# A change to a kernel

A Trainium2 kernel in raw Bass. Each change is traced through the code before it is run; then its result is given, and at the end why.

## The inputs

The reference program's inputs, by name, type and shape:

~~~text
x: float32 [16, 128, 256]
ctx_1024: float32 [16, 128, 256]
L0_attn_Wqkv: float32 [768, 256]
L0_attn_bqkv: float32 [768]
L0_attn_gq: float32 [256]
L0_attn_gk: float32 [256]
L0_attn_Wout: float32 [256, 256]
L0_attn_bout: float32 [256]
L0_attn_gout: float32 [256]
L0_xattn_Wq: float32 [256, 256]
L0_xattn_Wk: float32 [256, 256]
L0_xattn_Wv: float32 [256, 256]
L0_xattn_Wproj: float32 [256, 256]
L0_ffn_attention_mask: float32 [4, 1, 1024, 1024]
L0_ffn_position_ids: int32 [4, 1024]
L0_ffn_router_w: float32 [256, 1]
L0_ffn_router_b: float32 [1]
L0_ffn_wq: float32 [256, 256]
L0_ffn_wk: float32 [256, 256]
L0_ffn_wv: float32 [256, 256]
L0_ffn_wo: float32 [256, 256]
L0_ffn_w1: float32 [256, 1024]
L0_ffn_w2: float32 [1024, 256]
L0_ffn_ln1: float32 [256]
L0_ffn_ln2: float32 [256]
L1_attn_w_qkv: float32 [256, 768]
L1_attn_b_qkv: float32 [768]
L1_attn_w_proj: float32 [256, 256]
L1_attn_b_proj: float32 [256]
L1_xattn_Wq: float32 [256, 256]
L1_xattn_Wk: float32 [256, 256]
L1_xattn_Wv: float32 [256, 256]
L1_xattn_Wo: float32 [256, 256]
L1_xattn_bo: float32 [256]
L1_ffn_router_w: float32 [16, 256]
L1_ffn_bias: float32 [16]
L1_ffn_gate_w: float32 [16, 256, 256]
L1_ffn_up_w: float32 [16, 256, 256]
L1_ffn_down_w: float32 [16, 256, 256]
L1_ffn_sh_gate_w: float32 [256, 512]
L1_ffn_sh_up_w: float32 [256, 512]
L1_ffn_sh_down_w: float32 [512, 256]
~~~

## The kernel

This version passes the check below. Parts that the changes do not touch are left out, as marked.

~~~python
from contextlib import ExitStack
import numpy as np
import concourse.bass as bass
from concourse import mybir
from concourse.alu_op_type import AluOpType as ALU
F32 = mybir.dt.float32
F32R = mybir.dt.float32r
BF16 = mybir.dt.bfloat16
I32 = mybir.dt.int32
ACT = mybir.ActivationFunctionType
AX = mybir.AxisListType
P = 128
B = 16
D = 256
KC = D // P
H = 16
HD = D // H
# ... lines 18 to 20 left out
SCALE = HD ** -0.5
# ... lines 22 to 25 left out
TSEQ = 8
# ... lines 27 to 30 left out
XW = D + 2
# ... lines 32 to 45 left out
NEG = -1e30
# ... lines 47 to 50 left out
def layout(*fields):
    at, where = 0, {}
    for name, width in fields:
        where[name] = slice(at, at + width)
        at += width
    return where, at
# ... lines 57 to 59 left out
ROWS, N_ROWS = layout(("bqkv", 3 * D), ("gq", D), ("gk", D), ("bout", D), ("gout", D), ("ln1", D),
                      ("ln2", D), ("bv", D), ("bproj", D), ("bo", D), ("router_b", 1), ("ebias", E))
COLS, N_COLS = layout(("bqk", 2 * KC), ("router_w", KC))
def constants():
# ... lines 64 to 67 left out
    c[:, CONST["causal"]] = np.where(j <= p, 0.0, NEG)
# ... lines 69 to 85 left out
class Turn:
    def __init__(self, b, p, half):
        self.b, self.p, self.half = b, p, half
        self.peeled = isinstance(b, int)
def turn(b):
    return Turn(b, b % 2, b // 2)
class Step:
    def __init__(self, sem, n, round=0, turns=B):
        self.sem, self.n, self.round, self.turns = sem, n, round, turns
    def again(self, round):
        return Step(self.sem, self.n, round, self.turns)
    def at(self, t, k, back=0):
        return self.n * (t.b + self.turns * self.round - back) + k
    def end(self):
        return self.n * self.turns * (self.round + 1)
def wait(eng, step, t, k, back=0):
    if t.peeled and t.b + step.turns * step.round < back:
        return
    eng.wait_ge(step.sem, step.at(t, k, back))
def wait_end(eng, step):
    eng.wait_ge(step.sem, step.end())
def pipelined(eng, stages, start=0, stop=B, peel=0):
    deepest = max(lag for _, lag in stages)
    first = start + max(deepest + deepest % 2 + 2, peel)
    def iteration(i):
        for stage, lag in stages:
            if start <= i - lag < stop:
                stage(turn(i - lag))
    for i in range(start, first):
        iteration(i)
    with eng.Fori(first // 2, stop // 2) as j:
        for u in (0, 1):
            for stage, lag in stages:
                b = u - lag
                stage(Turn(2 * j + b, b % 2, j + b // 2))
    for i in range(stop, stop + deepest):
        iteration(i)
def chained(eng, rounds):
    deepest = max(lag for _, lag in rounds[0])
    first = deepest + deepest % 2 + 2
    def iteration(i):
        for k, (_, lag) in enumerate(rounds[0]):
            b = i - lag
            if 0 <= b < B * len(rounds):
                rounds[b // B][k][0](turn(b % B))
    for n, stages in enumerate(rounds):
        for i in range(first):
            iteration(B * n + i)
        with eng.Fori(first // 2, B // 2) as j:
            for u in (0, 1):
                for stage, lag in stages:
                    b = u - lag
# ... lines 138 to 143 stand in the diff
        def sb(name, shape, dt=F32):
            return ctx.enter_context(nc.sbuf_tensor(name, shape, dt))
        def sem(name):
# ... lines 147 to 149 left out
        bank = [ctx.enter_context(nc.psum_tensor(f"bank{i}", [P, 512], F32)) for i in range(8)]
        X = sb("X", [P, B, XW])
        const = sb("const", [P, N_CONST])
        rows = sb("rows", [P, N_ROWS])
        cols = sb("cols", [P, N_COLS])
# ... lines 155 to 179 left out
        class Carve:
            def __init__(self, at):
                self.at = at
            def __call__(self, *shape):
                n = int(np.prod(shape))
                self.at += self.at % 2
                view = arena[:, self.at:self.at + n]
                self.at += n
                assert self.at <= ARENA, self.at
# ... lines 189 to 193 left out
        A = Carve(0)
# ... lines 195 to 215 left out
        b_wq = A(KC, D)
        b_wk = A(KC, D)
        b_wv = A(KC, D)
        b_wp = A(KC, D)
        b_A = A(KC, D)
        b_B = A(KC, D)
# ... lines 222 to 233 left out
        c_mask = A(4, P)
        c_posi = A(4)
        c_rw = A(KC, P)
        c_ET = A(B, P)
        c_proc = A(TILES, D)
        weights_end = A.at
        A = Carve(0)
# ... lines 241 to 264 left out
        c_x1 = [A(D) for _ in range(TILES)]
        A = Carve(weights_end)
        c_kexp = A(H, S)
        c_S = [A(H, S) for _ in range(TILES)]
# ... lines 269 to 275 stand in the diff
        d_qT = [A(KC, P) for _ in range(2)]
        d_kT = [A(KC, P) for _ in range(2)]
        d_kexp = [A(H, P) for _ in range(2)]
        d_v = [A(H, HV) for _ in range(2)]
# ... lines 280 to 288 left out
        assert A.at <= PLAIN
        A = Carve(0)
# ... lines 291 to 307 left out
        assert A.at <= PLAIN
# ... lines 309 to 315 left out
        l_bw = sem("l_bw")
        l_cw = sem("l_cw")
# ... lines 318 to 331 left out
        a_vb = step("a_vb", 1)
# ... lines 333 to 351 left out
        b_fold = step("b_fold", 2, 1)
        b_folded = step("b_folded", 2, 1)
        b_qp = step("b_qp", 1)
# ... lines 355 to 364 left out
        c_prep = sem("c_prep")
        c_wp = step("c_wp", 1)
# ... lines 367 to 384 left out
        def tile_major(first, last):
            def at(k, g):
                if first <= k <= last:
                    return TILES * first + (last - first + 1) * g + (k - first) + 1
                return stage_at(k, g)
            return at
# ... lines 391 to 427 left out
        f_wlc = step("f_wlc", 1, NE)
        f_ahc = step("f_ahc", 2, MT)
        f_alc = step("f_alc", 2, MT)
# ... lines 431 to 436 stand in the diff
            eng.sem_inc(held, 1)
        @block.sync
        def _(sp):
# ... lines 440 to 456 left out
            load_x(turn(0))
            sp.dma_start(const[:], a["const"]).then_inc(l_const, 16)
            load_x(turn(1))
            load_x(turn(2))
            sp.dma_start(X[:, :, 0:D], a["x"].rearrange("b p d -> p b d")).then_inc(l_x, 16)
            load_x(turn(3))
            sp.dma_start(b_wq, a["b_wq"]).then_inc(l_bw, 16)
            sp.dma_start(b_wk, a["b_wk"]).then_inc(l_bw, 16)
            sp.dma_start(b_wv, a["b_wv"]).then_inc(l_bw, 16)
            sp.dma_start(b_wp, a["b_wp"]).then_inc(l_bw, 16)
            load_x(turn(4))
            sp.dma_start(c_wqkv, a["c_wqkv"]).then_inc(l_cw, 16)
            sp.dma_start(c_wo, a["c_wo"]).then_inc(l_cw, 16)
            load_x(turn(5))
            sp.dma_start(c_w1, a["c_w1"]).then_inc(l_cw, 16)
            load_x(turn(6))
            sp.dma_start(c_w2, a["c_w2"]).then_inc(l_cw, 16)
            load_x(turn(7))
            sp.dma_start(c_mask, a["mask"]).then_inc(l_cw, 16)
            sp.dma_start(c_posi.bitcast(I32), a["pos"]).then_inc(l_cw, 16)
            with sp.Fori(4, B // 2) as j:
                for u in (0, 1):
                    load_x(Turn(2 * j + u, u, j))
            load_ctx_b(turn(0))
            load_ctx_b(turn(1))
            with sp.Fori(1, B // 2) as j:
                for u in (0, 1):
                    load_ctx_b(Turn(2 * j + u, u, j))
# ... lines 485 to 488 left out
            load_ctx_e(turn(0))
            load_ctx_e(turn(1))
            with sp.Fori(1, B // 2) as j:
                for u in (0, 1):
                    load_ctx_e(Turn(2 * j + u, u, j))
            sp.dma_start(f_ws[0], a["f_w"][0]).then_inc(l_ew[0], 16)
            sp.wait_ge(normed.sem, normed.again(E_).end())
            sp.dma_start(f_ws[1], a["f_w"][1]).then_inc(l_ew[1], 16)
            with sp.Fori(1, NE // 2) as j:
# ... lines 498 to 500 left out
            for b in range(B):
                sp.wait_ge(normed.sem, normed.again(F_).at(turn(b), 1))
# ... lines 503 to 506 left out
        def _(pool):
            def copy_x(round, before):
                step_ = copied.again(XT[round])
                def stage(t):
                    wait(pool, normed.again(before), t, 1)
                    wait(pool, turned.again(XT[round]), t, 1, back=2)
                    pool.tensor_copy(xs[t.p][:], X[:, t.b, 0:D]).then_inc(step_.sem, 1)
                return stage
            def ln_power(round):
                st, rs, nd = stats.again(round), rstd.again(round), normed.again(round)
                def stage(t):
                    wait(pool, st, t, 2)
                    wait(pool, nd, t, 1, back=2)
                    pool.tensor_tensor(lr[t.p][:, 0:1], mv[t.p][:, 1:2], c("ln_eps"), ALU.add).then_inc(rs.sem, 1)
                    wait(pool, rs, t, 1)
                    pool.tensor_tensor(lr[t.p][:, 1:2], lr[t.p][:, 0:1], c("half")[:, 0:1], ALU.pow).then_inc(rs.sem, 1)
                return stage
            pool.wait_ge(l_const, 16)
            def a_swap_(t):
# ... lines 526 to 534 left out
            def a_turn_(t):
# ... lines 536 to 538 left out
            def a_rms_(t):
# ... lines 540 to 543 left out
                pool.tensor_tensor(a_r[t.p], a_ms[t.p], c("half"), ALU.pow).then_inc(a_rms.sem, 1)
            def a_orms_(t):
                wait(pool, a_osq, t, 1)
                wait(pool, a_y, t, 1, back=2)
# ... lines 548 to 559 stand in the diff
                    pool.tensor_scalar(c_st[g][0:S, 1 + k:2 + k], c_st[g][0:S, k:k + 1], FFN_EPS, None,
                                       ALU.add).then_inc(c_pool, 1)
                    pool.wait_ge(c_pool, 2 * (k // 2 * TILES + g) + 1)
                    pool.tensor_tensor(c_st[g][0:S, 4 + k:5 + k], c_st[g][0:S, 1 + k:2 + k], c("half", S)[:, 0:1],
# ... lines 564 to 568 left out
            pipelined(pool, [(c_ets_, 0), (ln_power(C_), 3)])
            rounds = []
            for n, round in enumerate((D_, E_)):
                def d_kx_(t, n=n):
                    kx = d_kx.again(n)
                    wait(pool, d_sp.again(n), t, NQ, back=2)
                    for k in range(KC):
                        wait(pool, d_qkc.again(n), t, k + 1)
                        pool.tensor_tensor(d_kexp[t.p][:, k * HH:(k + 1) * HH, :],
                                           d_kT[t.p][:, k:k + 1, :].to_broadcast([P, HH, P]),
                                           c("heads").unsqueeze(2).to_broadcast([P, HH, P]),
                                           ALU.mult).then_inc(kx.sem, 1)
                def d_xb_(t, n=n, round=round):
# ... lines 582 to 584 left out
                    pool.tensor_tensor(d_xb[t.p], X[:, t.b, 0:D], row("bproj" if n == 0 else "bo"),
                                       ALU.add).then_inc(d_xbc.sem, 1)
                rounds.append([(ln_power(round), 4), (copy_x(round, round - 1), 0), (d_xb_, 3), (d_kx_, 1)])
# ... lines 588 to 600 left out
            def f_low(j, last=False):
                for i in range(2 * G):
                    f_al_(Turn(2 * G * j + i, i % 2, 0))
# ... lines 604 to 609 left out
            def f_power(g):
                for b in range(TG * g, TG * (g + 1)):
                    ln_power(F_)(turn(b))
            f_wl_(0, 0)
            pipelined(pool, [(copy_x(F_, E_), 0)])
            f_low(0)
            with pool.Fori(1, NE // 2 - 1) as j:
# ... lines 617 to 620 left out
        def _(pe):
            def turn_x(round, free=None):
                tu = turned.again(XT[round])
                def stage(t):
                    wait(pe, copied.again(XT[round]), t, 1)
                    wait(pe, xt_done.again(XT[round]), t, 1, back=1)
                    if free is not None and t.peeled:
                        free(t)
                    for k in range(KC):
                        m = pe.transpose(bank[0][:, k * P:(k + 1) * P], xs[t.p][:, k * P:(k + 1) * P], ident)
                    m.then_inc(tu.sem, 1)
                return stage
            def product(o, lhs, rhs):
                n = len(lhs)
                for k in range(n):
                    m = pe.matmul(o, lhs[k], rhs[k], start=k == 0, stop=k == n - 1)
                return m
# ... lines 638 to 642 left out
            def a_qkp_(t):
                pe.wait_ge(l_inT[t.p], 16 * (t.half + 1))
                wait(pe, a_qkb, t, 1, back=1)
                product(bank[1][:, 0:2 * D], [inT[t.p][:, k, :] for k in range(KC)],
                        [a_w[:, k, 0:2 * D] for k in range(KC)]).then_inc(a_qkp.sem, 1)
            def a_vp_(t):
                wait(pe, a_vb, t, 1, back=1)
                product(bank[2][:, 0:D], [inT[t.p][:, k, :] for k in range(KC)],
                        [a_w[:, k, 2 * D:3 * D] for k in range(KC)]).then_inc(a_vp.sem, 1)
            def a_kv_(t):
# ... lines 653 to 656 left out
                wait(pe, a_vb, t, 1)
# ... lines 658 to 663 left out
            def a_nd_(t):
# ... lines 665 to 671 left out
            def a_atp_(t):
# ... lines 673 to 675 left out
            def a_op_(t):
                if t.peeled and t.b == 0:
                    pe.wait_ge(l_awo, 16)
                wait(pe, a_atc, t, 1)
# ... lines 680 to 693 stand in the diff
                if t.peeled and t.b == 0:
                    wait_end(pe, b_folded)
                for k in range(KC):
                    m = product(bank[1][:, k * P:(k + 1) * P], [b_A[:, j, k * P:(k + 1) * P] for j in range(KC)],
                                [xT[t.p][:, j, :] for j in range(KC)])
                m.then_inc(b_qp.sem, 1)
            def b_v_(t):
                pe.wait_ge(l_inT[t.p], 16 * (B // 2 + t.half + 1))
                wait(pe, b_vc, t, 1, back=1)
                product(bank[2][:, 0:D], [inT[t.p][:, k, :] for k in range(KC)],
                        [b_B[:, k, :] for k in range(KC)]).then_inc(b_vp.sem, 1)
            def b_s_(t):
# ... lines 706 to 710 left out
                product(bank[3][:, 0:P], [b_qT[t.p][:, k, :] for k in range(KC)],
                        [inT[t.p][:, k, :] for k in range(KC)]).then_inc(b_sp.sem, 1)
            def b_pT_(t):
# ... lines 714 to 718 left out
            def b_y_(t):
                wait(pe, b_pTc, t, 2)
                wait(pe, b_vc, t, 1)
                wait(pe, b_y, t, 1, back=1)
# ... lines 723 to 729 stand in the diff
                if t.peeled and t.b == 0:
                    pe.wait_ge(c_prep, 4)
# ... lines 732 to 738 stand in the diff
                    if first:
                        wait_end(pe, b_y)
                        wait_end(pe, a_ob)
                    m = 3 if not t.peeled else min(t.b, 3)
                    wait(pe, c_hot, t, 1)
                    wait(pe, c_Uc, t, 1, back=1)
                    pe.matmul(bank[3][:, 0:S], c_mask[:, m, :], c_E[t.p][:, 0:S], start=True, stop=True)\
                      .then_inc(c_Up.sem, 1)
                    wait(pe, c_ETc, t, 1, back=1)
                    pe.transpose(bank[5][0:S, 0:P], c_E[t.p][:, 0:S], ident).then_inc(c_ETp.sem, 1)
                    pe.matmul(bank[2 + 4 * g][0:S, 0:XW], c_E[t.p][:, 0:S], X[:, t.b, :],
                              start=first, stop=last).then_inc(c_gp.sem, 1)
                return stage
            def c_masks_(g):
                def stage(t):
                    first, last = t.peeled and t.b == TSEQ * g, t.peeled and t.b == TSEQ * (g + 1) - 1
                    wait(pe, c_Uc, t, 1)
                    pe.matmul(bank[4 + 3 * g][0:S, 0:S], c_U[t.p][:, 0:S], c_E[t.p][:, 0:S],
                              start=first, stop=last).then_inc(c_mp.sem, 1)
                return stage
            for g in range(TILES):
                pipelined(pe, [(c_masks_(g), 2), (c_gather_(g), 1)], TSEQ * g, TSEQ * (g + 1), peel=4)
            pe.wait_ge(l_cw, 96)
            tiles = [(g, turn(g)) for g in range(TILES)]
            for g, t in tiles:
                pe.wait_ge(c_dve, dve_at(1, g))
                if g == 0:
                    wait_end(pe, xt_done.again(XT[C_]))
# ... lines 767 to 770 left out
            for g, t in tiles:
# ... lines 772 to 777 left out
                product(bank[2 + g][0:S, 0:2 * D], lhs, [c_wqkv[:, k, 0:2 * D] for k in range(KC)])\
                    .then_inc(c_pe, 1)
            for g, t in tiles:
                lhs = [c_hT[:, k, g * S:(g + 1) * S] for k in range(KC)]
                product(bank[4 + g][0:S, 0:D], lhs, [c_wqkv[:, k, 2 * D:3 * D] for k in range(KC)])\
# ... lines 783 to 819 left out
            for g, t in tiles:
                pe.wait_ge(c_act, act_at(6, g))
                product(bank[4 * g + 2][0:S, 0:D], [c_oT[g][:, k, :] for k in range(KC)],
# ... lines 823 to 830 left out
            for q in range(FC // 2):
                o = bank[(0, 1, 4, 5)[q]]
                for i in range(2):
                    f = 2 * q + i
                    m = product(o[:, i * TILES * S:(i + 1) * TILES * S],
# ... lines 836 to 839 left out
            for g, t in tiles:
                product(bank[4 * g + 2][0:S, 0:D], [c_gT[:, f, g * S:(g + 1) * S] for f in range(FC)],
                        [c_w2[:, f, :] for f in range(FC)]).then_inc(c_pe, 1)
            def c_scatter_(g):
                def stage(t):
                    wait(pe, c_etsc, t, 1)
                    wait(pe, c_y, t, 1, back=2)
                    if t.peeled and t.b == TSEQ * g:
                        pe.wait_ge(c_dve, dve_at(14, 1))
                    pe.matmul(bank[t.p][:, 0:D], c_ets[t.p][0:S], c_proc[0:S, g, :], start=True, stop=True)\
                      .then_inc(c_sp.sem, 1)
                return stage
            for g in range(TILES):
                pipelined(pe, [(c_scatter_(g), 0)], TSEQ * g, TSEQ * (g + 1), peel=2)
            rounds = []
            for n, round in enumerate((D_, E_)):
# ... lines 856 to 860 left out
                def d_turn_(t, n=n, round=round):
                    wait(pe, d_atc.again(n), t, 1, back=4)
                    turn_x(round, bank0_free)(t)
                def d_proj_(t, n=n, round=round, weight=weight):
# ... lines 865 to 871 left out
                    for k in range(KC):
                        product(bank[1][:, k * P:(k + 1) * P], [wq[:, j, k * P:(k + 1) * P] for j in range(KC)],
# ... lines 874 to 887 left out
                def d_scores_(r, n=n):
                    def stage(t):
                        if r % 2 == 0:
                            wait(pe, d_qkc.again(n), t, KC + r // 2 + 1)
                            wait(pe, d_kx.again(n), t, r // 2 + 1)
                        if r < 2:
                            wait(pe, d_max.again(n), t, 2 * (NQ + r - 1), back=1)
                        else:
                            wait(pe, d_max.again(n), t, 2 * (r - 1))
                        o = bank[3 + r % 2]
                        m = pe.matmul(o[:], d_qT[t.p][:, r // 2, :],
                                      d_kexp[t.p][:, QH * r:QH * (r + 1), :].rearrange("p a b -> p (a b)"),
                                      start=True, stop=n == 0)
                        if n == 1:
                            for i in range(QH):
                                m = pe.matmul(o[:, i * P:(i + 1) * P], ident_bf[:], causal_bf[:],
                                              start=False, stop=i == QH - 1)
                        m.then_inc(d_sp.sem, 1)
                    return stage
                def d_pT_(r, n=n):
                    def stage(t):
                        wait(pe, d_exp.again(n), t, r + 1)
                        if r < 2:
                            wait(pe, d_pTc.again(n), t, NQ + r - 1, back=1)
                        else:
                            wait(pe, d_pTc.again(n), t, r - 1)
                        for i in range(QH):
                            m = pe.transpose(bank[5 + r % 2][:, i * P:(i + 1) * P], d_S[t.p][:, QH * r + i, :], ident)
                        m.then_inc(d_pTp.sem, 1)
                    return stage
                def d_pv_(r, n=n):
                    def stage(t):
                        wait(pe, d_pTc.again(n), t, r + 1)
                        if r == 0:
                            wait(pe, d_vc.again(n), t, 1)
                            wait(pe, d_div.again(n), t, 2, back=1)
                        for h in range(QH * r, QH * (r + 1)):
                            m = pe.matmul(bank[7][:, h * HV:(h + 1) * HV], d_pT[t.p][:, h, :], d_v[t.p][:, h, :],
                                          start=True, stop=True)
                        m.then_inc(d_pv.sem, 1)
                    return stage
                def d_atp_(t, n=n, round=round):
# ... lines 930 to 933 left out
                    else:
                        wait(pe, xt_done.again(XT[round]), Turn(t.b + 3, 0, 0), 1)
                    transposes(bank[0][:, D:2 * D], lambda k: d_at[t.p][:, k * P:(k + 1) * P], KC, P)\
                        .then_inc(d_atp.sem, 1)
                def d_out_(t, n=n, weight=weight):
# ... lines 939 to 942 left out
                    else:
                        wait(pe, d_vc.again(n), Turn(t.b + 2, 0, 0), 1)
                    product(bank[2][:, D:2 * D], [d_atT[t.p][:, k, :] for k in range(KC)],
# ... lines 946 to 951 left out
            def f_lg_(t):
                wait(pe, xt_done.again(XT[F_]), t, 1)
                wait(pe, f_lc, t, 1, back=2)
                product(bank[1 + t.p][:, 0:E], [xT[t.p][:, k, :] for k in range(KC)],
                        [f_rw[:, k, :] for k in range(KC)]).then_inc(f_lp.sem, 1)
            def f_turn_(t):
# ... lines 958 to 960 left out
                turn_x(F_)(t)
            pipelined(pe, [(f_turn_, 0), (f_lg_, 1)])
# ... lines 963 to 965 left out
            def split_product(o, lhs, rhs):
                n = len(lhs)
                for k in range(n):
                    for i, (x_, y_) in enumerate(((0, 0), (0, 1), (1, 0))):
# ... lines 970 to 992 left out
            def pair(j):
                for i in range(2 * G):
                    g, p = i % G, i // G
                    f_up(Turn(2 * G * j + i, i % 2, 0), p, g, 2 * j + p)
                    if i or not isinstance(j, int):
                        f_down(Turn(2 * G * j + i - 1, (i - 1) % 2, 0), (i - 1) // G % 2)
            pair(0)
            with pe.Fori(1, NE // 2) as j:
                pair(j)
            f_down(turn(MT - 1), 1)
        @block.scalar
        def _(act):
            act.dma_start(a_w, a["a_w"]).then_inc(l_aw, 16)
            first = ROWS["gk"].stop
            act.dma_start(rows[:, 0:first], a["rows"][0:first].partition_broadcast(P)).then_inc(l_rows, 16)
            act.dma_start(a_wout, a["a_wout"]).then_inc(l_awo, 16)
            act.dma_start(rows[:, first:], a["rows"][first:].partition_broadcast(P)).then_inc(l_rest, 16)
            act.dma_start(cols[:], a["cols"]).then_inc(l_rest, 16)
            def copy_xT(round, before, reader):
                xd = xt_done.again(XT[round])
                def stage(t):
                    wait(act, turned.again(XT[round]), t, 1)
                    if t.peeled and t.b < 2:
                        if round == E_:
                            wait(act, before, t, 1, back=2)
                        elif before is not None:
                            wait_end(act, before)
                    else:
                        wait(act, reader, t, 1, back=2)
                    if round == F_:
                        wait(act, f_xlc, t, 1, back=2)
                    act.copy(xT[t.p][:], bank[0][:, 0:D].rearrange("p (k t) -> p k t", k=KC)).then_inc(xd.sem, 1)
                return stage
            def a_sq_(t):
# ... lines 1027 to 1031 left out
            def a_relu_(t):
# ... lines 1033 to 1039 left out
            def a_fTc_(t):
                wait(act, a_fTp, t, 1)
                wait(act, a_nd, t, 1, back=2)
                act.copy(a_fT[t.p], bank[4][:, 0:D].rearrange("p (k t) -> p k t", k=KC)).then_inc(a_fTc.sem, 1)
            def a_atc_(t):
                wait(act, a_atp, t, 1)
                wait(act, a_op, t, 1, back=2)
                act.copy(a_atT[t.p], bank[6][:, 0:D].rearrange("p (k t) -> p k t", k=KC)).then_inc(a_atc.sem, 1)
            def a_osq_(t):
# ... lines 1049 to 1059 stand in the diff
                act.copy(b_qT[t.p], bank[1][:, 0:D].rearrange("p (k t) -> p k t", k=KC)).then_inc(b_qc.sem, 1)
            def b_exp_(t):
                wait(act, b_max, t, 1)
                wait(act, b_pTp, t, 1, back=2)
# ... lines 1064 to 1070 stand in the diff
                act.copy(c_U[t.p][:, 0:S], bank[3][:, 0:S]).then_inc(c_Uc.sem, 1)
                wait(act, c_ETp, t, 1)
                act.copy(c_ET[0:S, t.b, :], bank[5][0:S, 0:P]).then_inc(c_ETc.sem, 1)
            def c_wc_(t):
# ... lines 1075 to 1081 stand in the diff
                act.wait_ge(c_dve, dve_at(0, g))
                act.activation(c_sqs[g][0:S, 0, :], c_sel[g][0:S, 0:D], ACT.Square, scale=D ** -0.5, accum_out=c_st[g][0:S, 0:1])\
                   .then_inc(c_act, 1)
            for g in tiles:
                act.wait_ge(c_pe, pe_at(0, g))
                act.copy(c_hT[:, :, g * S:(g + 1) * S], bank[g][:, 0:KC * S].rearrange("p (k t) -> p k t", k=KC))\
                   .then_inc(c_act, 1)
            for g in tiles:
# ... lines 1090 to 1092 left out
                act.copy(c_v[g][0:S, :, 0:HD], bank[4 + g][0:S, 0:D].rearrange("p (h d) -> p h d", h=H))\
                   .then_inc(c_act, 1)
            for g in tiles:
                act.wait_ge(c_pe, pe_at(3, g))
                act.mul(c_qT[g], bank[6 + g][:, 0:KC * S].rearrange("p (k t) -> p k t", k=KC), SCALE)\
                   .then_inc(c_act, 1)
            for g in tiles:
# ... lines 1100 to 1102 left out
                for r in range(NQ):
                    m = act.copy(c_pT[g][0:S, QH * r:QH * (r + 1), :],
                                 bank[4 * g + r][0:S, 0:QH * S].rearrange("p (a b) -> p a b", a=QH))
                m.then_inc(c_act, 1)
            for g in tiles:
                act.wait_ge(c_pe, pe_at(7, g))
                act.copy(c_oT[g], bank[4 * g + 1][:, 0:KC * S].rearrange("p (k t) -> p k t", k=KC))\
# ... lines 1110 to 1114 left out
            for g in tiles:
                act.wait_ge(c_pe, pe_at(9, g))
                act.copy(c_hT[:, :, g * S:(g + 1) * S],
# ... lines 1118 to 1125 left out
            for n, round in enumerate((D_, E_)):
                def d_qkc_(t, n=n):
# ... lines 1128 to 1131 left out
                    for k in range(KC):
                        act.activation(d_kT[t.p][:, k, :], bank[1][:, D + k * P:D + (k + 1) * P], ACT.Identity,
                                       bias=cols[:, KC + k:KC + k + 1] if n == 0 else 0.0).then_inc(qk.sem, 1)
                    for k in range(KC):
                        act.activation(d_qT[t.p][:, k, :], bank[1][:, k * P:(k + 1) * P], ACT.Identity, scale=SCALE,
                                       bias=d_bq[:, k:k + 1] if n == 0 else 0.0).then_inc(qk.sem, 1)
                def d_exp_(r, n=n):
                    def stage(t):
                        wait(act, d_max.again(n), t, 2 * r + 2)
                        v = d_S[t.p][:, QH * r:QH * (r + 1), :]
                        act.activation(v, v, ACT.Exp).then_inc(d_exp.sem, 1)
                    return stage
                def d_pTc_(r, n=n):
                    def stage(t):
                        wait(act, d_pTp.again(n), t, r + 1)
                        wait(act, d_pv.again(n), t, NQ, back=2)
                        act.copy(d_pT[t.p][:, QH * r:QH * (r + 1), :],
                                 bank[5 + r % 2][:].rearrange("p (a b) -> p a b", a=QH)).then_inc(d_pTc.sem, 1)
                    return stage
                def d_atc_(t, n=n):
                    wait(act, d_atp.again(n), t, 1)
                    wait(act, d_op.again(n), t, 1, back=2)
                    act.copy(d_atT[t.p], bank[0][:, D:2 * D].rearrange("p (k t) -> p k t", k=KC))\
                       .then_inc(d_atc.sem, 1)
                reader = d_vp.again(n) if n == 0 else d_qkp.again(n)
                before = c_wp if n == 0 else d_vp.again(1)
                rounds.append([(d_exp_(0), 2), (d_exp_(1), 2), (copy_xT(round, before, reader), 0), (d_exp_(2), 2),
# ... lines 1159 to 1161 left out
            def f_wh_(e, p):
# ... lines 1163 to 1165 left out
                act.copy(f_wh[p][:], f_ws[p]).then_inc(f_whc.sem, 1)
            f_wh_(0, 0)
            def f_xh_(t):
                wait(act, xt_done.again(XT[F_]), t, 1)
                act.copy(f_xh[:].rearrange("p k (b t) -> p k b t", b=B)[:, :, t.b, :], xT[t.p][:])\
                    .then_inc(f_xhc.sem, 1)
            pipelined(act, [(copy_xT(F_, d_qkp.again(1), f_lp), 0), (f_xh_, 1)])
# ... lines 1173 to 1179 left out
            def f_ah_(m):
                for c_ in range(KC):
                    wait(act, f_mul, m, c_ + 1)
                    wait(act, f_dp, m, 2, back=2)
                    act.copy(f_ah[m.p][:, c_, :], f_a[m.p][:, c_, :]).then_inc(f_ahc.sem, 1)
            def f_high(j, last=False):
                for i in range(2 * G):
                    m = Turn(2 * G * j + i, i % 2, 0)
# ... lines 1188 to 1194 left out
            with act.Fori(1, NE // 2 - 1) as j:
# ... lines 1196 to 1198 left out
        def _(dve):
            def ln_stats(round):
                def stage(t):
                    ln_bn(round)(t)
                    ln_aggr(round)(t)
                return stage
            def ln_bn(round):
                def stage(t):
                    if round in (A_, C_):
                        wait(dve, a_y if round == A_ else c_y, t, 2 if round == A_ else 1)
                    dve.bn_stats(bn[t.p][:], y[t.p][:]).then_inc(stats.sem, 1)
                return stage
            def ln_aggr(round):
                st = stats.again(round)
                def stage(t):
                    wait(dve, rstd.again(round), t, 1, back=2)
                    wait(dve, st, t, 1)
                    hold(dve)
                    dve.bn_aggr(mv[t.p][:], bn[t.p][:]).then_inc(st.sem, 1)
                return stage
            def ln_final(round, to=None):
                nd = normed.again(round)
                def stage(t):
                    wait(dve, rstd.again(round), t, 2)
                    o = X[:, t.b, 0:D] if to is None else to(t)
                    dve.tensor_scalar(o, y[t.p][:], mv[t.p][:, 0:1], lr[t.p][:, 1:2], ALU.subtract, ALU.mult)\
                       .then_inc(nd.sem, 1)
                return stage
# ... lines 1227 to 1232 left out
            for i, gain in enumerate(("gq", "gk")):
# ... lines 1234 to 1240 left out
            def a_qkb_(t):
# ... lines 1242 to 1246 left out
            def a_vb_(t):
                wait(dve, a_vp, t, 1)
                wait(dve, a_kvp, t, 1, back=2)
                dve.tensor_tensor(a_v[t.p][:, :, 0:P], bank[2][:, 0:D].rearrange("p (k n) -> p k n", k=KC),
                                  row("bqkv")[:, 2 * D:3 * D].rearrange("p (k n) -> p k n", k=KC), ALU.add)\
                   .then_inc(a_vb.sem, 1)
            def a_rope_(t):
# ... lines 1254 to 1256 left out
            def a_kvm_(t):
# ... lines 1258 to 1260 left out
                dve.tensor_tensor(a_kv[t.p][:, :, 0:P], kv[:, :, 0:P],
                                  c("blocks").unsqueeze(1).to_broadcast([P, KC, P]), ALU.mult).then_inc(a_kvm.sem, 1)
                dve.tensor_tensor(a_kv[t.p][:, :, P:NW], kv[:, :, P:P + 1].to_broadcast([P, KC, HH]),
                                  c("heads").unsqueeze(1).to_broadcast([P, KC, HH]), ALU.mult).then_inc(a_kvm.sem, 1)
            def a_div_(t):
# ... lines 1266 to 1272 left out
                dve.tensor_tensor(a_at[t.p].rearrange("p (k h d) -> p k h d", k=KC, h=HH),
                                  nd[:, :, 0:P].rearrange("p k (h d) -> p k h d", h=HH),
                                  a_rden[t.p].unsqueeze(3).to_broadcast([P, KC, HH, HD]), ALU.mult)\
                   .then_inc(a_div.sem, 1)
            def a_ob_(t):
# ... lines 1278 to 1283 left out
            def a_y_(t):
                wait(dve, a_orms, t, 2)
                wait(dve, normed, t, 1, back=2)
                dve.scalar_tensor_tensor(out=y[t.p][:], in0=a_o[t.p], scalar=a_or[t.p][:, 1:2], in1=row("gout"),
                                         op0=ALU.mult, op1=ALU.mult).then_inc(a_y.sem, 1)
            def a_sum_(t):
                if t.peeled and t.b == 0:
# ... lines 1291 to 1298 stand in the diff
                dve.tensor_copy(b_v[t.p], bank[2][:, 0:D]).then_inc(b_vc.sem, 1)
            def b_max_(t):
                wait(dve, b_sp, t, 1)
# ... lines 1302 to 1305 left out
            def b_pTc_(t):
# ... lines 1307 to 1312 left out
            def b_y_(t):
                wait(dve, b_yp, t, 1)
                wait(dve, b_pTc, t, 1)
                wait(dve, normed.again(B_), t, 1, back=2)
                dve.scalar_tensor_tensor(out=y[t.p][:], in0=bank[5][:, 0:D], scalar=b_rsum[t.p],
# ... lines 1318 to 1330 stand in the diff
                wait(dve, c_wc, t, 1)
                wait(dve, c_kept, t, 1, back=2)
                dve.tensor_tensor_reduce(c_cmp[t.p][:, 0, :], w, ident, 1.0, 0.0, ALU.mult, ALU.add, col)\
                   .then_inc(c_cnt.sem, 1)
                wait(dve, c_cnt, t, 1)
                dve.tensor_scalar(c_cmp[t.p][:, 1, :], w, col, 0.0, ALU.is_gt, ALU.add,
                                  accum_out=gt).then_inc(c_cnt.sem, 1)
                dve.tensor_scalar(c_cmp[t.p][:, 2, :], w, col, 0.0, ALU.is_ge, ALU.add,
                                  accum_out=ge).then_inc(c_cnt.sem, 1)
# ... lines 1340 to 1346 stand in the diff
                m.then_inc(c_place, 1)
                dve.wait_ge(c_place, n_place[0])
            wait_end(dve, c_kept)
# ... lines 1350 to 1355 left out
            place(dve.tensor_copy(X[:, :, D:D + 1], c_counts[:, :, 0:1]))
# ... lines 1357 to 1361 left out
            pipelined(dve, [(c_hot_, 0)])
# ... lines 1363 to 1368 left out
            def done(m):
# ... lines 1370 to 1372 left out
            for g in tiles:
                wait(dve, c_gp, turn(TSEQ * (g + 1) - 1), 1)
                chain(dve.tensor_copy(c_sel[g][0:S], bank[2 + 4 * g][0:S, 0:XW]))
                wait(dve, c_mp, turn(TSEQ * (g + 1) - 1), 1)
                done(dve.tensor_tensor(c_msk[g][0:S], bank[4 + 3 * g][0:S, 0:S], c("apart", S), ALU.add))
            for g in tiles:
                dve.wait_ge(c_pool, 2 * g + 2)
                done(dve.scalar_tensor_tensor(out=c_hn[g][0:S], in0=c_sel[g][0:S, 0:D], scalar=c_st[g][0:S, 4:5],
                                              in1=row("ln1", S), op0=ALU.mult, op1=ALU.mult))
            two_pi = [6.28125, 1.93500518798828125e-3, 3.0199159819e-7]
            for g in tiles:
# ... lines 1384 to 1393 left out
                done(dve.tensor_scalar(c_arg[g][0:S, 0, :], r, -PI, PI, ALU.max, ALU.min))
            for g in tiles:
                dve.wait_ge(c_pe, pe_at(1, g))
                done(dve.tensor_copy(c_x[g][0:S], bank[2 + g][0:S, 0:2 * D]))
            for g in tiles:
# ... lines 1399 to 1403 left out
                bc = lambda v: v.unsqueeze(1).to_broadcast([S, 2 * H, 8])
# ... lines 1405 to 1409 left out
                done(dve.tensor_tensor(c_z[g][0:S], c_z[g][0:S], c_x[g][0:S], ALU.add))
            for g in tiles:
# ... lines 1412 to 1414 left out
                for k in range(KC):
                    kT = bank[6 + g][:, (KC + k) * S:(KC + k + 1) * S]
                    done(dve.tensor_tensor(c_kexp[:, k * HH:(k + 1) * HH, :],
                                           kT.unsqueeze(1).to_broadcast([P, HH, S]),
                                           c("heads").unsqueeze(2).to_broadcast([P, HH, S]), ALU.mult))
            for g in tiles:
                dve.wait_ge(c_pe, pe_at(4, g))
                for r in range(NQ):
                    m = dve.tensor_tensor(c_S[g][0:S, QH * r:QH * (r + 1), :],
                                          bank[4 * g + r][0:S, 0:QH * S].rearrange("p (a b) -> p a b", a=QH),
                                          c_msk[g][0:S].unsqueeze(1).to_broadcast([S, QH, S]), ALU.add)
                done(m)
                dve.wait_ge(c_dve, dve_at(7, g))
                done(dve.tensor_reduce(c_mx[g][0:S], c_S[g][0:S], AX.X, ALU.max))
                dve.wait_ge(c_dve, dve_at(8, g))
                done(dve.tensor_tensor(c_S[g][0:S], c_S[g][0:S], c_mx[g][0:S].unsqueeze(2).to_broadcast([S, H, S]),
                                       ALU.subtract))
            for g in tiles:
# ... lines 1433 to 1435 left out
                done(dve.tensor_tensor(c_at[g][0:S].rearrange("p (h d) -> p h d", h=H), o[:, :, 0:HD],
                                       c_rs[g][0:S].unsqueeze(2).to_broadcast([S, H, HD]), ALU.mult))
            for g in tiles:
                dve.wait_ge(c_pe, pe_at(8, g))
                done(dve.tensor_tensor(c_x1[g][0:S], bank[4 * g + 2][0:S, 0:D], c_sel[g][0:S, 0:D], ALU.add))
            for g in tiles:
                dve.wait_ge(c_pool, 2 * (TILES + g) + 2)
                done(dve.scalar_tensor_tensor(out=c_hn[g][0:S], in0=c_x1[g][0:S], scalar=c_st[g][0:S, 6:7],
                                              in1=row("ln2", S), op0=ALU.mult, op1=ALU.mult))
            for g in tiles:
                dve.wait_ge(c_pe, pe_at(10, g))
                done(dve.tensor_tensor(c_x1[g][0:S], bank[4 * g + 2][0:S, 0:D], c_x1[g][0:S], ALU.add))
            for g in tiles:
                dve.wait_ge(c_dve, dve_at(13, g))
                done(dve.tensor_scalar(c_proc[0:S, g, :], c_x1[g][0:S], c_sel[g][0:S, D:D + 1], None, ALU.mult))
            def c_y_(t):
                wait(dve, c_sp, t, 1)
                wait(dve, normed.again(C_), t, 1, back=2)
                dve.scalar_tensor_tensor(out=y[t.p][:], in0=X[:, t.b, 0:D],
                                         scalar=keep1[:, bass.ds(t.b, 1)],
                                         in1=bank[t.p][:, 0:D], op0=ALU.mult, op1=ALU.add).then_inc(c_y.sem, 1)
            pipelined(dve, [(ln_final(C_), 2), (ln_aggr(C_), 1), (c_y_, 0), (ln_bn(C_), 0)])
            dve.tensor_scalar(d_bq, cols[:, 0:KC], SCALE, None, ALU.mult).then_inc(d_prep, 1)
# ... lines 1459 to 1461 left out
            for n, round in enumerate((D_, E_)):
# ... lines 1463 to 1472 left out
                def d_max_(r, n=n):
                    dm = d_max.again(n)
                    def stage(t):
                        wait(dve, d_sp.again(n), t, r + 1)
                        s_ = bank[3 + r % 2][:].rearrange("p (a b) -> p a b", a=QH)
                        mx = d_mx[t.p][:, QH * r:QH * (r + 1)]
                        dve.tensor_reduce(mx, s_, AX.X, ALU.max).then_inc(dm.sem, 1)
                        wait(dve, dm, t, 2 * r + 1)
                        wait(dve, d_pTp.again(n), t, NQ, back=2)
                        dve.tensor_tensor(d_S[t.p][:, QH * r:QH * (r + 1), :], s_,
                                          mx.unsqueeze(2).to_broadcast([P, QH, P]), ALU.subtract).then_inc(dm.sem, 1)
# ... lines 1484 to 1517 left out
            def f_acc_(m, g, e):
                for i in range(TG):
# ... lines 1520 to 1523 left out
                    dve.scalar_tensor_tensor(out=X[:, b, 0:D],
                                             in0=bank[4 + 2 * m.p + i // 2][:, (i % 2) * D:(i % 2 + 1) * D],
                                             scalar=f_comb[:, b, bass.ds(e, 1)],
                                             in1=X[:, b, 0:D], op0=ALU.mult, op1=ALU.add).then_inc(f_acc.sem, 1)
# ... lines 1528 to 1537 left out
            at = 0
# ... lines 1539 to 1590 left out
            def f_stats_(t):
                st = stats.again(F_)
                wait(dve, rstd.again(F_), t, 1, back=2)
                wait(dve, f_acc, turn(MT - G + t.b // TG), t.b % TG + 1)
                dve.bn_stats(bn[t.p][:], X[:, t.b, 0:D]).then_inc(st.sem, 1)
# ... lines 1596 to 1618 left out
def kernel(x, ctx_1024, L0_attn_Wqkv, L0_attn_bqkv, L0_attn_gq, L0_attn_gk, L0_attn_Wout, L0_attn_bout, L0_attn_gout,
# ... lines 1620 to 1672 left out
    done = run_bass_kernel_spmd(nc, [given], core_ids=[0])
    return done.results[0]["out_x"]
~~~

## The check

Each version is built for the chip and then run in the instruction-level simulator with its race detector on. The run must end, and the outputs must be finite and agree with the reference within bounds. A version can fail by a data race, a semaphore race, a deadlock, NaN or inf, wrong values, a read of memory that it has not written, or a refusal by the build. The simulator fills memory that was never written with NaN and refuses most reads of bytes that still belong to an earlier tile. The race detector takes semaphore waits and drains, with what follows from them, as order. Queue order serves between TensorE's matmuls and transposes, except in the row-tile case below; on another engine it does not order a compute instruction's write after an earlier compute instruction's read, whatever the distance. It also counts as data races, when nothing orders them, two engines on one PSUM bank and 32-partition quadrant, reads included; two matmuls from different row tiles of one tiling mode into one bank and quadrant; and two Pool instructions in which different Q7 cores both read or both write the same 16 partitions, the cores being counted from each operand's start partition. A wait on an engine's compute instruction covers its earlier compute instructions. Most reads of SBUF or PSUM bytes last written under another tensor's name are refused, padding included.

## Change 1, to the kernel above

~~~diff
--- before.py
+++ after.py
@@ -138,6 +138,31 @@
                     stage(Turn(2 * j + b, b % 2, j + b // 2))
     for i in range(deepest):
         iteration(B * len(rounds) + i)
+def overlapped(eng, *pipelines):
+    def iteration(k, i):
+        stages, _, between = pipelines[k]
+        if i in between:
+            between[i]()
+        for stage, lag in stages:
+            if 0 <= i - lag < B:
+                stage(turn(i - lag))
+    done = 0
+    for k, (stages, _, _) in enumerate(pipelines):
+        deepest = max(lag for _, lag in stages)
+        first = max(deepest + deepest % 2 + 2, done + done % 2)
+        for i in range(done, first):
+            iteration(k, i)
+        with eng.Fori(first // 2, B // 2) as j:
+            for u in (0, 1):
+                for stage, lag in stages:
+                    b = u - lag
+                    stage(Turn(2 * j + b, b % 2, j + b // 2))
+        done = 0
+        for i in range(B, B + deepest):
+            iteration(k, i)
+            if k + 1 < len(pipelines) and i >= pipelines[k + 1][1]:
+                iteration(k + 1, done)
+                done += 1
 def build(nc, a):
     out = a["out"]
     with ExitStack() as ctx:
@@ -269,7 +294,6 @@
         c_mx = [A(H) for _ in range(TILES)]
         c_pT = [A(H, S) for _ in range(TILES)]
         c_gT = A(FC, TILES * S)
-        print("C end", A.at, "A weights_end", weights_end)
         A = Carve(0)
         d_w = [A(KC, 4 * D) for _ in range(2)]
         d_bq = A(KC)
@@ -431,6 +455,7 @@
         f_dp = step("f_dp", 2, MT)
         f_acc = step("f_acc", TG, MT)
         A_, B_, C_, D_, E_, F_ = range(6)
+        AFTER_A, AFTER_B = 17, 16
         XT = {B_: 0, C_: 1, D_: 2, E_: 3, F_: 4}
         block = ctx.enter_context(nc.Block())
         def hold(eng):
@@ -548,12 +573,14 @@
                 pool.tensor_tensor(a_or[t.p][:, 0:1], a_oms[t.p], c("rms_eps")[:, 0:1], ALU.add).then_inc(a_orms.sem, 1)
                 wait(pool, a_orms, t, 1)
                 pool.tensor_tensor(a_or[t.p][:, 1:2], a_or[t.p][:, 0:1], c("half")[:, 0:1], ALU.pow).then_inc(a_orms.sem, 1)
-            pipelined(pool, [(ln_power(A_), 6), (a_orms_, 5), (a_swap_, 1), (a_turn_, 1), (a_rms_, 1)])
-            pipelined(pool, [(copy_x(B_, A_), 0), (ln_power(B_), 5)])
             def c_kept_(t):
                 wait(pool, c_cnt, t, 4)
                 pool.tensor_copy(c_counts[:, t.b, :], c_small[t.p]).then_inc(c_kept.sem, 1)
-            pipelined(pool, [(copy_x(C_, B_), 0), (c_kept_, 4)])
+            overlapped(pool,
+                ([(ln_power(A_), 6), (a_orms_, 5), (a_swap_, 1), (a_turn_, 1),
+                 (a_rms_, 1)], 0, {}),
+                ([(copy_x(B_, A_), 0), (ln_power(B_), 5)], AFTER_A, {}),
+                ([(copy_x(C_, B_), 0), (c_kept_, 4)], AFTER_B, {}))
             for k in (0, 2):
                 for g in range(TILES):
                     pool.wait_ge(c_act, act_at(0 if k == 0 else 7, g))
@@ -680,14 +707,14 @@
                 wait(pe, a_ob, t, 1, back=1)
                 product(bank[7][:, 0:D], [a_atT[t.p][:, k, :] for k in range(KC)],
                         [a_wout[:, k, :] for k in range(KC)]).then_inc(a_op.sem, 1)
-            pipelined(pe, [(a_nd_, 4), (a_kv_, 3), (a_qkp_, 0), (a_atp_, 4), (a_vp_, 1), (a_op_, 4)])
-            pe.wait_ge(l_bw, 64)
-            wait_end(pe, a_vb)
-            for n, (o, wl, wr) in enumerate(((bank[1], b_wq, b_wk), (bank[2], b_wv, b_wp))):
-                for k in range(KC):
-                    m = product(o[:, k * D:(k + 1) * D], [wl[:, e, k * P:(k + 1) * P] for e in range(KC)],
-                                [wr[:, e, :] for e in range(KC)])
-                m.then_inc(b_fold.sem, 1)
+            def b_fold_():
+                pe.wait_ge(l_bw, 64)
+                wait_end(pe, a_vb)
+                for o, wl, wr in ((bank[1], b_wq, b_wk), (bank[2], b_wv, b_wp)):
+                    for k in range(KC):
+                        m = product(o[:, k * D:(k + 1) * D], [wl[:, e, k * P:(k + 1) * P] for e in range(KC)],
+                                    [wr[:, e, :] for e in range(KC)])
+                    m.then_inc(b_fold.sem, 1)
             def b_q_(t):
                 wait(pe, xt_done.again(XT[B_]), t, 1)
                 wait(pe, b_qc, t, 1, back=1)
@@ -723,7 +750,6 @@
                 if t.peeled and t.b == 0:
                     wait_end(pe, a_div)
                 pe.matmul(bank[5][:, 0:D], b_pT[t.p], b_v[t.p], start=True, stop=True).then_inc(b_yp.sem, 1)
-            pipelined(pe, [(b_pT_, 3), (b_s_, 2), (turn_x(B_), 0), (b_q_, 1), (b_v_, 2), (b_y_, 3)])
             def c_w_(t):
                 wait(pe, xt_done.again(XT[C_]), t, 1)
                 wait(pe, c_wc, t, 1, back=1)
@@ -732,7 +758,12 @@
                     wait_end(pe, b_qc)
                 product(bank[1][:, 0:P], [c_rw[:, k, :] for k in range(KC)],
                         [xT[t.p][:, k, :] for k in range(KC)]).then_inc(c_wp.sem, 1)
-            pipelined(pe, [(turn_x(C_), 0), (c_w_, 1)])
+            overlapped(pe,
+                ([(a_nd_, 4), (a_kv_, 3), (a_qkp_, 0), (a_atp_, 4), (a_vp_, 1),
+                 (a_op_, 4)], 0, {}),
+                ([(b_pT_, 3), (b_s_, 2), (turn_x(B_), 0), (b_q_, 1), (b_v_, 2),
+                 (b_y_, 3)], AFTER_A, {1: b_fold_}),
+                ([(turn_x(C_), 0), (c_w_, 1)], AFTER_B, {}))
             def c_gather_(g):
                 def stage(t):
                     first, last = t.peeled and t.b == TSEQ * g, t.peeled and t.b == TSEQ * (g + 1) - 1
@@ -1049,11 +1080,11 @@
                 wait(act, a_ob, t, 1)
                 wait(act, a_orms, t, 1, back=2)
                 act.activation(a_sqs[t.p][:, 2, :], a_o[t.p], ACT.Square, scale=D ** -0.5, accum_out=a_oms[t.p]).then_inc(a_osq.sem, 1)
-            pipelined(act, [(a_osq_, 5), (a_fTc_, 3), (a_sq_, 1), (a_relu_, 2), (a_atc_, 4)])
-            act.wait_ge(b_fold.sem, 1)
-            act.mul(b_A, bank[1][:].rearrange("p (k n) -> p k n", k=KC), SCALE).then_inc(b_folded.sem, 1)
-            act.wait_ge(b_fold.sem, 2)
-            act.copy(b_B, bank[2][:].rearrange("p (k n) -> p k n", k=KC)).then_inc(b_folded.sem, 1)
+            def b_folded_():
+                act.wait_ge(b_fold.sem, 1)
+                act.mul(b_A, bank[1][:].rearrange("p (k n) -> p k n", k=KC), SCALE).then_inc(b_folded.sem, 1)
+                act.wait_ge(b_fold.sem, 2)
+                act.copy(b_B, bank[2][:].rearrange("p (k n) -> p k n", k=KC)).then_inc(b_folded.sem, 1)
             def b_qc_(t):
                 wait(act, b_qp, t, 1)
                 wait(act, b_sp, t, 1, back=2)
@@ -1064,7 +1095,6 @@
                 wait(act, b_pTc, t, 1, back=2)
                 act.activation(b_p[t.p], b_s[t.p], ACT.Exp, bias=b_nmax[t.p], scale=-1.0,
                                accum_out=b_sum[t.p]).then_inc(b_exp.sem, 1)
-            pipelined(act, [(copy_xT(B_, None, b_qp), 0), (b_qc_, 1), (b_exp_, 2)])
             def c_U_(t):
                 wait(act, c_Up, t, 1)
                 wait(act, c_mp, t, 1, back=2)
@@ -1075,7 +1105,10 @@
                 wait(act, c_wp, t, 1)
                 wait(act, c_cnt, t, 4, back=2)
                 act.activation(c_wr[t.p], bank[1][:, 0:P], ACT.Identity, bias=row("router_b")).then_inc(c_wc.sem, 1)
-            pipelined(act, [(copy_xT(C_, b_qp, c_wp), 0), (c_wc_, 1)])
+            overlapped(act,
+                ([(a_osq_, 5), (a_fTc_, 3), (a_sq_, 1), (a_relu_, 2), (a_atc_, 4)], 0, {}),
+                ([(copy_xT(B_, None, b_qp), 0), (b_qc_, 1), (b_exp_, 2)], AFTER_A, {1: b_folded_}),
+                ([(copy_xT(C_, b_qp, c_wp), 0), (c_wc_, 1)], AFTER_B, {}))
             pipelined(act, [(c_U_, 0)])
             tiles = range(TILES)
             for g in tiles:
@@ -1291,8 +1324,6 @@
                     dve.wait_ge(l_x, 16)
                 wait(dve, a_y, t, 1)
                 dve.tensor_tensor(y[t.p][:], y[t.p][:], X[:, t.b, 0:D], ALU.add).then_inc(a_y.sem, 1)
-            pipelined(dve, [(a_ob_, 5), (ln_aggr(A_), 6), (a_div_, 4), (a_kvm_, 3), (ln_final(A_), 6),
-                            (a_rope_, 2), (a_y_, 5), (a_qkb_, 0), (a_sum_, 5), (a_vb_, 1), (ln_bn(A_), 5)])
             def b_vc_(t):
                 wait(dve, b_vp, t, 1)
                 wait(dve, b_yp, t, 1, back=2)
@@ -1318,13 +1349,13 @@
                                          in1=X[:, t.b, 0:D], op0=ALU.mult, op1=ALU.add).then_inc(b_y.sem, 1)
                 wait(dve, b_y, t, 1)
                 ln_stats(B_)(t)
-            pipelined(dve, [(b_y_, 4), (b_pTc_, 3), (b_max_, 2), (ln_final(B_), 4), (b_vc_, 2)])
-            dve.wait_ge(l_cw, 96)
-            dve.tensor_copy(c_rw, cols[:, COLS["router_w"]].unsqueeze(2).to_broadcast([P, KC, P])).then_inc(c_prep, 1)
-            dve.tensor_scalar(c_mask, c_mask, NEG, None, ALU.max).then_inc(c_prep, 1)
-            dve.tensor_copy(X[:, 0:3, D + 1:D + 2], c_posi.bitcast(I32)[:, 0:3].unsqueeze(2)).then_inc(c_prep, 1)
-            dve.tensor_copy(X[:, 3:B, D + 1:D + 2],
-                            c_posi.bitcast(I32)[:, 3:4].unsqueeze(2).to_broadcast([P, B - 3, 1])).then_inc(c_prep, 1)
+            def c_prep_():
+                dve.wait_ge(l_cw, 96)
+                dve.tensor_copy(c_rw, cols[:, COLS["router_w"]].unsqueeze(2).to_broadcast([P, KC, P])).then_inc(c_prep, 1)
+                dve.tensor_scalar(c_mask, c_mask, NEG, None, ALU.max).then_inc(c_prep, 1)
+                dve.tensor_copy(X[:, 0:3, D + 1:D + 2], c_posi.bitcast(I32)[:, 0:3].unsqueeze(2)).then_inc(c_prep, 1)
+                dve.tensor_copy(X[:, 3:B, D + 1:D + 2],
+                                c_posi.bitcast(I32)[:, 3:4].unsqueeze(2).to_broadcast([P, B - 3, 1])).then_inc(c_prep, 1)
             def c_cnt_(t):
                 w = c_wr[t.p]
                 col, gt, ge, tie = (c_small[t.p][:, i:i + 1] for i in range(4))
@@ -1340,7 +1371,12 @@
                 dve.scalar_tensor_tensor(out=c_cmp[t.p][:, 3, :], in0=w, scalar=col, in1=c("before"),
                                          op0=ALU.is_equal, op1=ALU.mult, accum_out=tie)\
                    .then_inc(c_cnt.sem, 1)
-            pipelined(dve, [(c_cnt_, 0)])
+            overlapped(dve,
+                ([(a_ob_, 5), (ln_aggr(A_), 6), (a_div_, 4), (a_kvm_, 3),
+                 (ln_final(A_), 6), (a_rope_, 2), (a_y_, 5), (a_qkb_, 0), (a_sum_, 5),
+                 (a_vb_, 1), (ln_bn(A_), 5)], 0, {}),
+                ([(b_y_, 4), (b_pTc_, 3), (b_max_, 2), (ln_final(B_), 4), (b_vc_, 2)], AFTER_A, {}),
+                ([(c_cnt_, 1)], AFTER_B, {0: c_prep_}))
             n_place = [0]
             def place(m):
                 n_place[0] += 1
~~~

### Trace

1. The hunks in order.
- `overlapped` is new. It peels and loops like `pipelined`, but during a drain it also issues the next pipeline's first iterations; `between` inserts a function at one iteration.
- A `print` goes. `AFTER_A, AFTER_B = 17, 16` arrive.
- Pool: the A, B and C-routing pipelines merge (semaphores copied, turned, rstd, c_kept; buffers xs, lr).
- PE: the same merge. The fold (banks 1, 2) becomes `b_fold_` at B iteration 1. Banks 0 to 5 are used in B, 0 and 1 in C.
- ACT: the same; `b_folded_` at B iteration 1.
- DVE: the same; `c_prep_` at C iteration 0, and `c_cnt_` gets lag 1.

2. Counts in `overlapped`. `done` is the number of iterations already issued.
- Pool A: deepest 6, first 8, Fori(4,8), drain 16..21. B starts at 17, so done=5. B: deepest 5, first max(8,6)=8, so 5..7 are peeled. Its drain 16..20 gives C done=5; first max(6,6)=6.
- PE: A drain 16..19, done=3; B first max(6,4)=6; drain 16..18, done=3; C first 4.
- ACT: A drain 16..20, done=4; B first max(4,4)=4 with no peel left; drain 16..17, done=2; C first 4.
- DVE: A drain 16..21, done=5; B first 6; drain 16..19, done=4; C first 4, Fori(2,8).

No iteration is skipped or doubled, and every `first` is even. Looped turns start at first − deepest ≥ 2, so `back=2` and the `t.b == 0` tests stay in peeled code. `between` indices 1 and 0 fall in the overlapped drains on the three engines that use them.

3. Do shared semaphores keep their order? `stats` is incremented on DVE by A's `ln_bn`/`ln_aggr` and by B's `b_y_`, which ends with `ln_stats(B_)(t)`. `b_y_` has lag 4, so turn 0 is issued at DVE i=21, after A's `ln_aggr(15)` and `ln_final(15)` in the same trip. `normed` follows the same way. `rstd`: Pool's `ln_power(B_)(0)` is B iteration 5, after the drain that ends with `ln_power(A_)(15)`. `copied`, `turned` and `xt_done` are unused in A; B's last increments are at iteration 15, C's first at 16. Every count keeps its meaning.

4. Shared y, bn, mv, lr. `wait(dve, normed.again(B_), t, 1, back=2)` for turn 0 is not skipped, since 0+16 is not below 2; it waits for 15, the normed of A's turn 14, the last user of slot 0. Turn 1 waits for 16. `ln_aggr` and `ln_power` carry similar waits. `copy_x(B_, A_)` waits normed of its own turn before reading X.

5. Does the fold meet A in banks 1 and 2? PE i=18 issues A's part, then `b_fold_`: `wait_end(pe, a_vb)`. DVE issues `a_qkb_(15)` at i=15 and `a_vb_(15)` at i=16, so that wait covers both banks' readers. ACT reads them after `act.wait_ge(b_fold.sem, 1)` and 2; `b_q_(0)` has `wait_end(pe, b_folded)`, covering both banks again.

6. Other banks at the A/B seam. `b_s_(0)` writes bank 3 at PE i=19, after A's `nd(15)`; `b_pT_(0)` runs at B iteration 3, after all of A on PE. `b_y_(0)` has `wait_end(pe, a_div)` for bank 5. Bank 0 is written by `turn_x(B_)(0)` at PE i=17, earlier relative to A than before. Printed A stages use banks 1, 2, 4, 6, 7; the banks of `a_kv_` and `a_nd_` are left out, so bank 0 in A cannot be read off, though nothing printed puts A there.

7. Is there a cycle in A/B?
- PE i=17: A part, then `turn_x(0)`, needing Pool's copy at i=17, behind `a_orms_(12)`, which needs ACT `a_osq_(12)`, `a_ob(12)` and `a_op(12)` of PE i=16.
- PE i=18: `b_q_(0)` needs `b_folded_`, behind ACT's A part at 18: `a_osq_(13)` (DVE i=18, from `a_op(13)` of PE 17), `a_fTc_(15)` and `a_atc_(14)` (both PE 18's A part, before the fold).
- DVE i=19: A part, needing `nd(15)`, first in PE 19, and `a_orms(14)` from ACT 19's A part; then `b_max_(0)` needs `b_s_(0)` in PE 19. PE's `op(15)` needs `a_atc(15)` (ACT 19) and `a_ob(14)`, first in DVE 19. ACT 19's `b_exp_(0)` follows `a_osq_(14)`.
- DVE i=20: `a_ob_(15)` needs PE 19 and otherwise older trips, and the A part ends before `b_pTc_(0)`. DVE i=21: `ln_final(A_)(15)` needs Pool 21, whose preceding `copy_x(3)` needs `turned(1)`.

Each dependence points to an earlier trip or to A's part of the same trip.

8. And in B/C? PE 16 `turn_x(C_)(0)` needs `xt_done` of B's turn 15 and Pool's copy of turn 0. PE 17's `c_w_(0)` needs `c_prep` 4, issued by DVE after its B trip 16, and `wait_end(pe, b_qc)` from ACT 16. `c_prep_` waits l_cw 96, the six loads. DVE 17's `c_cnt_(0)` follows `b_max_(15)`, so ACT's `b_exp_(15)` and then `c_wc_(0)` can proceed. PE 18's `b_y_(15)` needs DVE 18, which comes after `c_cnt_(0)`; that needs `c_w_(0)` of PE 17.

DVE 19: `ln_final(B_)(15)` needs Pool 20's `ln_power(15)`, whose stats DVE has just issued. Then `c_cnt_(2)` needs `c_kept_(0)` at Pool C iteration 4; its `copy_x(4)` needs `turned(2)` from PE 18. In general `c_cnt(k)` needs `c_kept(k-2)` behind `copy_x(k+2)` and `turn(k)`, issued before `c_w(k-1)`; `turn(k)` needs only older ACT copies. No ring forms.

9. C's buffers against B's. xT: turns 0 and 1 use `wait_end(act, before)` with b_qp, later ones c_wp with back 2. Bank 1: `b_qc` end, then c_wc back 1. Bank 0: xt_done back 1. c_rw and c_mask lie beside the b weights in one carve, before `weights_end`. `c_prep_` writes X columns D+1 only, while B touches 0:D. c_wr is guarded by c_cnt back 2, c_small by c_kept back 2. Where c_wr, c_cmp and c_small lie is left out; if they overlay a live b buffer it would be a race, but no printed line says so.

10. Operands are unchanged, so legality does not move. The new function names `b_fold_`, `b_folded_` and `c_prep_` do not clash with the semaphores.

11. Weighing: no printed line breaks order, count or liveness. The riskiest new access is `b_fold_` writing banks 1 and 2 while A drains, closed by `wait_end(pe, a_vb)`. The remaining doubt is an unseen overlay or bank 0 use, which would be a data race. The forecast is a pass.

Verdict before the run: it passes the check (chance of passing: 75 in 100).

### Result

The version passed the check.

## Why change 1 passed

A near version deadlocked:

~~~text
DeadlockException: Deadlock detected!
simulate(): machine quiescent with 10 timeline(s) still parked — deadlock:
  Core 0: ACT waits for DVE, DVE waits for ACT.
  The program has branches, so an instruction said to be still to come may never run.
  Core 0: ACT is stuck at I-5771 (EventSemaphore, just before kernel.py:1096): b_max (Sem154) is 15 and must be >= 16. DVE I-10217 (ISA, kernel.py:1335) would add 1, but comes 16 instructions after I-7811, where DVE is stuck.
[cut]
~~~

From that version to this one:

~~~diff
--- before.py
+++ after.py
@@ -1377,5 +1377,5 @@
                  (a_vb_, 1), (ln_bn(A_), 5)], 0, {}),
                 ([(b_y_, 4), (b_pTc_, 3), (b_max_, 2), (ln_final(B_), 4), (b_vc_, 2)], AFTER_A, {}),
-                ([(c_cnt_, 0)], AFTER_B, {0: c_prep_}))
+                ([(c_cnt_, 1)], AFTER_B, {0: c_prep_}))
             n_place = [0]
             def place(m):
~~~

The place where it could most easily have broken is the B-to-C seam on DVE. C iteration 0 is issued there at i=16, before B's trip 17. `b_max_` has lag 2, so `b_max_(15)` is in trip 17. ACT's drain at i=17 issues `b_exp_(15)`, which has `wait(act, b_max, t, 1)`, and only afterwards `c_wc_(0)`. `c_cnt_(0)` in turn has `wait(dve, c_wc, t, 1)`.

With `(c_cnt_, 0)`, `c_cnt_(0)` sits in DVE trip 16, ahead of `b_max_(15)`. DVE would wait for `c_wc_(0)`, which is behind `b_exp_(15)`, which waits for `b_max_(15)`, which is behind DVE's wait: a ring. The message shows the ACT half: "b_max (Sem154) is 15 and must be >= 16", with DVE's increment 16 instructions after its stop. It does not name DVE's wait; likely it is the `c_wc` one.

`([(c_cnt_, 1)], AFTER_B, {0: c_prep_})` moves `c_cnt_(0)` to trip 17, after `b_max_(15)`, while `c_prep_` stays at trip 16, early enough for `c_w_(0)`.

The deciding rule comes from the code and the message: a wait blocks everything later on its in-order queue, so an increment queued behind it cannot release it.

On a chip. No chip run of this version is shown, and a pass in the simulator leaves that open.

The trace in hindsight. Step 8 decided it: "`c_cnt_(0)` follows `b_max_(15)`, so ACT's `b_exp_(15)` and then `c_wc_(0)` can proceed".

Two generalisations are false. Step 7: "Each dependence points to an earlier trip or to A's part of the same trip"; `b_max_(0)` in DVE 19 needs `b_s_(0)`, B's part of PE 19, as that step itself records. Step 8: "`turn(k)` needs only older ACT copies"; `turn_x` also waits `copied`, from Pool. Neither closes a ring. Step 7 also takes `a_orms(14)` "from ACT 19's A part"; Pool's `a_orms_` increments that semaphore, after ACT's `a_osq_(14)`, and no ring follows from this either.

Steps 6 and 9 left bank 0 in A and the places of c_wr, c_cmp and c_small open, on left-out lines; the pass settles both for the simulator. Step 11 called `b_fold_` riskiest, while the near version broke at `c_cnt_`'s lag.

To carry over. When one pipeline's first iterations are interleaved into another's drain on several in-order queues, check for each early stage that no increment its producer's queue needs first is issued later on the stage's own queue; one trip of lag can decide it.
